# A change to a kernel

A Trainium2 kernel in raw Bass. Each change is traced through the code before it is run; then its result is given, and at the end why.

## The inputs

From the reference program:

~~~python
kernel_name = 'mk_gnn_resnorm_d2_gnn_r64_1c672e'
~~~

The reference program's inputs, by name, type and shape:

~~~text
x: float32 [50000, 128]
src: int32 [12500]
dst: int32 [12500]
L0_gnn_W1: float32 [128, 256]
L0_gnn_b1: float32 [256]
L0_gnn_W2: float32 [256, 128]
L0_gnn_b2: float32 [128]
L1_gnn_weight: float32 [4, 128, 128]
L1_gnn_w_ih: float32 [384, 128]
L1_gnn_w_hh: float32 [384, 128]
L1_gnn_b_ih: float32 [384]
L1_gnn_b_hh: float32 [384]
~~~

## The kernel

This version passes the check below. Parts that the changes do not touch are left out, as marked.

~~~python
import concourse.bass as bass
from concourse import mybir
from contextlib import ExitStack
def gcn_resnorm_ggnn_resnorm(
    nc: bass.Bass,
    x: bass.AP, src: bass.AP, dst: bass.AP,
    W1: bass.AP, b1: bass.AP, W2: bass.AP, b2: bass.AP,
    gw: bass.AP, w_ih: bass.AP, w_hh: bass.AP, b_ih: bass.AP, b_hh: bass.AP,
    out: bass.AP,
):
    f32 = mybir.dt.float32
    bf16 = mybir.dt.bfloat16
# ... lines 13 to 21 left out
    JD = 8
    DW = P * JD
    D = -(-N // DW)
# ... lines 25 to 41 left out
    def node_rows(t, e):
        return t[base(e):base(e) + DW, :].rearrange("(p j) f -> p j f", j=JD)
    def blocks_c(i):
        return min(JC, NT - i * JC)
# ... lines 46 to 63 left out
    def hop2(d, part):
        i, at = divmod(d - H2 - part, 2)
        return i if at == 0 and 0 <= i < NC else None
# ... lines 67 to 70 left out
    with ctx:
# ... lines 72 to 85 left out
        W12 = sb("W12", [P, P])
# ... lines 87 to 143 left out
        xT = sb("xT", [P, DW])
        xr = [sb(f"xr{i}", [P, JD, P]) for i in range(2)]
        z1 = sb("z1", [P, JD, P])
        xn = sb("xn", [P, JD, P])
        xf = sb("xf", [P, JD, P])
        vO = [sb(f"vO{i}", [P, JD, P]) for i in range(2)]
        stg = [sb(f"stg{i}", [P, JD, P]) for i in range(2)]
# ... lines 151 to 165 left out
        class Norm:
            def __init__(self, tag):
                self.st = sb("st" + tag, [P, JD, 6])
                self.ag = sb("ag" + tag, [P, JD, 2])
                self.rs = sb("rs" + tag, [P, JD])
                self.nm = sb("nm" + tag, [P, JD])
                self.stats = sem("stats_ready_" + tag)
                self.aggr = sem("aggr_ready_" + tag)
                self.rstd = sem("rstd_ready_" + tag)
                self.nmr = sem("nmr_ready_" + tag)
        ln1, ln2, lnG = Norm("1"), Norm("2"), Norm("G")
# ... lines 177 to 185 left out
        MU = bank("pM")
# ... lines 187 to 215 left out
        gated_ready = sem("gated_ready")
# ... lines 217 to 219 left out
        xT_ready = sem("xT_ready")
        zmm_filled = sem("zmm_filled")
# ... lines 222 to 224 left out
        xn_ready = sem("xn_ready")
        st_xn = sem("st_xn")
        x1_filled = sem("x1_filled")
        x1_ready = sem("x1_ready")
        t_filled = [sem(f"t{k}_filled") for k in range(1, 5)]
        e_ready = [sem(f"e{k}_ready") for k in range(1, 4)]
        st_stg = [sem("st_stg0"), sem("st_stg1")]
        ld_xf = sem("ld_xf")
        v_ready = sem("v_ready")
# ... lines 234 to 301 left out
        def _(sp):
# ... lines 303 to 306 left out
            def store_rows(d, k):
                e, n = (d if k == 1 else d - 1), stage(d, k)
                sp.wait_ge(e_ready[k - 1], e + 1)
# ... lines 310 to 313 left out
            def store_xn(e):
                sp.wait_ge(xn_ready, e + 1)
                sp.dma_start(node_rows(tx[0], e), xn[:, :, :]).then_inc(st_xn, 16)
            def store_out(e):
# ... lines 318 to 320 left out
                sp.dma_start(node_rows(out, e), vO[e % 2][:, :, :]).then_inc(st_out[e % 2], 16)
# ... lines 322 to 351 left out
            for d in range(D + 2):
                if 1 <= d <= D:
                    if d >= 2:
                        sp.wait_ge(v_ready, d - 1)
# ... lines 356 to 360 left out
                if i is not None:
                    sp.wait_ge(zD_ready, i + 1)
                    sp.dma_start(edge_rows(tz, NS, i * JC, blocks_c(i)), zD[:, 0:blocks_c(i), :]).then_inc(st_zD, 16)
                i = hop2(d, 0)
                if i is not None:
# ... lines 366 to 368 left out
                    sp.dma_start(zDr[:, 0:blocks_c(i), :], edge_rows(tz, NS, i * JC, blocks_c(i))).then_inc(ld_zD, 16)
# ... lines 370 to 372 left out
                    sp.dma_start(xdr[:, 0:blocks_c(i), :], edge_rows(xd_d, 0, i * JC, blocks_c(i))).then_inc(ld_xd, 16)
# ... lines 374 to 380 left out
                if i is not None:
                    sp.wait_ge(g_xd, 16 * (min(i * JC + JC, NT)))
                    sp.dma_start(edge_rows(xd_d, 0, i * JC, blocks_c(i)), xdA[i % 2][:, 0:blocks_c(i), :]).then_inc(st_xd[i % 2], 16)
                i = hop1(d)
                if i is not None:
                    sp.wait_ge(zs_ready, i + 1)
                    sp.dma_start(edge_rows(tz, 0, i * JC, blocks_c(i)), zs[:, 0:blocks_c(i), :]).then_inc(st_zs, 16)
# ... lines 388 to 391 left out
                i = hop2(d, 2)
                if i is not None:
                    sp.wait_ge(xn0_ready, i + 1)
                    sp.dma_start(edge_rows(tx[0], N, i * JC, blocks_c(i)), xn0[:, 0:blocks_c(i), :]).then_inc(st_xn0, 16)
# ... lines 396 to 416 left out
        def _(pool):
# ... lines 418 to 422 left out
            def rstd(ln, n, count, normed, before):
                pool.wait_ge(ln.aggr, n + 1)
# ... lines 425 to 449 left out
            def first_source(i):
                t, n = i * JC, blocks_c(i)
# ... lines 452 to 454 left out
                gather(recS, rec[:, :], srcI, t, n, s_recg, t)
                pool.wait_ge(m_filled, max(i - 1, 0))
                gather(xsA[i % 2], x[:, :], srcI, t, n, g_xs)
            def first_own(i):
                t, n = i * JC, blocks_c(i)
                pool.wait_ge(st_xd[i % 2], 16 * (i // 2))
                gather(xdA[i % 2], x[:, :], dstI, t, n, g_xd)
                pool.wait_ge(s_recg, 16 * (t + n))
                pool.wait_ge(g_xs, 16 * (t + n))
                nc.gpsimd.tensor_tensor(xsA[i % 2][:, 0:n, :], xsA[i % 2][:, 0:n, :],
                                        recS[:, t:t + n, 1].unsqueeze(2).broadcast_to([P, n, P]), ALU.mult).then_inc(ms_ready, 1)
                pool.wait_ge(g_xd, 16 * (t + n))
                pool.wait_ge(xddT_filled, max(i - 1, 0))
                nc.gpsimd.tensor_tensor(xddA[i % 2][:, 0:n, :], xdA[i % 2][:, 0:n, :],
                                        dinvD[:, t:t + n].unsqueeze(2).broadcast_to([P, n, P]), ALU.mult).then_inc(xdd_ready, 1)
            def second_rows(i):
                if i == 0:
                    pool.wait_ge(s_idx, 2)
                    pool.wait_ge(st_zs, 16 * NC)
                    pool.wait_ge(st_zD, 16 * NC)
                pool.wait_ge(m2_filled, i)
                gather(xs, tz[:, :], idxZ, i * JC, blocks_c(i), g_xs)
            def second_scaled(i):
                t, n = i * JC, blocks_c(i)
                pool.wait_ge(g_xs, 16 * (NT + t + n))
                nc.gpsimd.tensor_tensor(xs[:, 0:n, :], xs[:, 0:n, :],
                                        recS[:, t:t + n, 1].unsqueeze(2).broadcast_to([P, n, P]), ALU.mult).then_inc(ms_ready, 1)
            def kept(d, s):
                if d < SHARED or d >= D and s % 2 == 0 or d > D:
                    return
                n = step_no(d, s)
                h = x1T if s == 0 else hT[(d - s % 2) % 2]
                pool.wait_ge(z_ready, n + 1)
                pool.wait_ge(h_ready, n)
                nc.gpsimd.tensor_tensor(dS[:, :], zS[s % 2][:, :], h[:, :], ALU.mult).then_inc(zh_ready, 1)
            pool.wait_ge(s_const, 2)
            rstd(ln1, 0, JD, xn_ready, 0)
            pool.wait_ge(s_cols, 1)
            pool.wait_ge(s_recinit, 16)
            rec_scatter(0)
            for d in range(D + 2):
                i = hop2(d, 2)
                if i is not None:
                    rstd(lnG, i, blocks_c(i), xn0_ready, i)
                kept(d, 0)
                if d + 1 < D:
                    rstd(ln1, d + 1, JD, xn_ready, d + 1)
                kept(d, 1)
                if d < 4:
                    rec_scatter(3 * d + 1)
                    rec_scatter(3 * d + 2)
                if d == 4:
                    rec_scatter(3 * d + 1)
                i = hop1(d + 2)
                if i is not None:
                    first_source(i)
                i = hop2(d + 1, 0)
                if i is not None:
                    second_rows(i)
                kept(d, 2)
                if d >= 2:
                    rstd(ln2, d - 2, JD, o_ready, d - 2)
                if d < 4:
                    rec_scatter(3 * d + 3)
                i = hop1(d + 2)
                if i is not None:
                    first_own(i)
                i = hop2(d + 1, 0)
                if i is not None:
                    second_scaled(i)
                kept(d, 3)
            def scatter(g):
                pool.wait_ge(oE_ready, g + 1)
                if g == 0:
                    for a in range(2):
                        pool.wait_ge(st_out[a], 16 * ((D + 1 - a) // 2))
                for j in range(blocks_e(g)):
                    t = g * JE + j
                    nc.gpsimd.indirect_dma_start(
                        out=out[:, :], out_offset=bass.IndirectOffsetOnAxis(ap=scatI[:, t:t + 1], axis=0),
                        in_=group_rows(g)[:, j, :], in_offset=None, bounds_check=N - 1,
                        oob_is_err=False).then_inc(s_scat, 16)
            for l in range(LEVELS):
                if l == 0:
                    pool.wait_ge(m2_filled, NC)
                    pool.wait_ge(u2_ready, NC)
                    pool.wait_ge(st_xn, 16 * D)
                    pool.wait_ge(st_xn0, 16 * NC)
                else:
                    for a in range(2):
                        pool.wait_ge(st_stg[a], 16 * ((STAGED + 1 - a) // 2))
                        pool.wait_ge(st_edge[a], 16 * ((l * NG + 1 - a) // 2))
                for g in range(NG):
                    q = l * NG + g
                    if q >= 4:
                        pool.wait_ge(me_filled, q - 3)
                    gather(xsE[q % 4], tx[l][:, :], idxX, g * JE, blocks_e(g), g_edge[q % 4])
                    if l == LEVELS - 1 and g >= 11:
                        scatter(g - 11)
            for g in range(NG - 11, NG):
                scatter(g)
        @block.tensor
        def _(pe):
            def turn(to, rows, count, signal):
                for j in range(count):
                    ins = nc.tensor.transpose(to[:, j * P:(j + 1) * P], rows[:, j, :], ident[:, :])
                ins.then_inc(signal, 1)
            def back(to, cols, count, signal):
                for j in range(count):
                    ins = nc.tensor.transpose(to[:, j * P:(j + 1) * P], cols[:, j * P:(j + 1) * P], ident[:, :])
                ins.then_inc(signal, 1)
            def rows_by(to, left, right, count, signal):
                for j in range(count):
                    ins = nc.tensor.matmul(to[:, j * P:(j + 1) * P], left[:, j * P:(j + 1) * P], right[:, :],
                                           start=True, stop=True)
                ins.then_inc(signal, 1)
# ... lines 571 to 595 left out
            turn(MU, xr[0], JD, xt_filled)
            pe.wait_ge(s_wready, 1)
            pe.wait_ge(xT_ready, 1)
            rows_by(MU, xT, W12, JD, zmm_filled)
# ... lines 600 to 603 left out
            turn(MU, xr[1], JD, xt_filled)
# ... lines 605 to 610 left out
            pe.wait_ge(xn_ready, 1)
            pe.wait_ge(xT_ready, 2)
            turn(MU, xn, JD, x1_filled)
            def between(d, s):
                i = hop1(d)
                if s == 1 and i is not None:
# ... lines 617 to 619 left out
                    turn(MG, xsA[i % 2], blocks_c(i), m_filled)
                i = hop2(d, 0)
                if s == 1 and i is not None:
# ... lines 623 to 625 left out
                    elif i == 1:
# ... lines 627 to 629 left out
                    turn(MG, xs, blocks_c(i), m2_filled)
                i = hop2(d, 3)
                if s == 1 and i is not None:
                    pe.wait_ge(xn0_ready, i + 1)
                    if i + 1 < NC:
                        pe.wait_ge(g_ready, i + 2)
                    else:
                        pe.wait_ge(hE_ready, i)
                    turn(MG, xn0, blocks_c(i), xnT_filled)
            def after(d, s):
                i = hop1(d)
                if i is not None:
                    n = blocks_c(i)
                    if s == 1:
                        pe.wait_ge(mT_ready, i + 1)
                        rows_by(MG, mT, W12, n, zs_filled)
                    if s == 2:
                        pe.wait_ge(xdd_ready, i + 1)
                        pe.wait_ge(zs_ready, i + 1)
                        turn(MG, xddA[i % 2], n, xddT_filled)
                    if s == 3:
                        pe.wait_ge(self_ready, i + 1)
                        rows_by(MG, mT, W12, n, zD_filled)
                i = hop2(d, 0)
                if s == 2 and i is not None:
                    pe.wait_ge(agg_ready, NC + i + 1)
                    back(MG, agg[(NC + i) % 2], blocks_c(i), aggT_filled)
            def reset(d, s, h):
                n = step_no(d, s)
                if n:
                    pe.wait_ge(t_ready, n)
                    if (d, s) in ((0, 2), (1, 0), (D, 1), (D, 3)):
                        pe.wait_ge(z_ready, n)
                gate(U[s % 2], 0, h, r_filled)
            def new(d, s, h):
                n = step_no(d, s)
                if n:
                    pe.wait_ge(z_ready, n)
                gate(U[1 - s % 2], 2, h, n_filled)
            def update(d, s, h):
                pe.wait_ge(r_ready, step_no(d, s) + 1)
                gate(U[s % 2], 1, h, z_filled)
            for d in range(D + 2):
# ... lines 673 to 680 stand in the diff
                if d < D:
                    update(d, 0, x1T)
                    after(d, 0)
                if d >= 2:
# ... lines 685 to 691 stand in the diff
                    h = hT[(d - 1) % 2]
                    pe.wait_ge(h_ready, done(d - 1, 1))
                    reset(d, 1, h)
                    between(d, 1)
                    new(d, 1, h)
                    if d >= 2:
                        pe.wait_ge(v_ready, d - 1)
                    else:
                        pe.wait_ge(zadd_ready, d + 2)
                    back(MU, h, JD, t_filled[1])
                    update(d, 1, h)
                    after(d, 1)
                if d < D:
                    h = hT[d % 2]
                    pe.wait_ge(h_ready, done(d, 0))
                    reset(d, 2, h)
                    if d:
                        pe.wait_ge(e_ready[1], d)
                    else:
                        pe.wait_ge(zadd_ready, d + 2)
                    if d + 2 < D:
                        pe.wait_ge(ld_xr[d % 2], 16 * (d // 2 + 2))
                        turn(MU, xr[d % 2], JD, xt_filled)
                    new(d, 2, h)
                    update(d, 2, h)
                    if d + 2 < D:
                        pe.wait_ge(xT_ready, d + 3)
                    back(MU, h, JD, t_filled[0])
                    after(d, 2)
                if 1 <= d <= D:
# ... lines 722 to 748 stand in the diff
                if q >= 2:
                    pe.wait_ge(scan_ready, q - 1)
                else:
                    pe.wait_ge(hE_ready, NC)
                turn(MG[:, a * 512:(a + 1) * 512], xsE[q % 4], blocks_e(g), me_filled)
            def rows_of(q):
                g, a = q % NG, q % 2
                pe.wait_ge(h_ready, DENSE + q + 1)
                pe.wait_ge(t_ready, DENSE + q + 1)
                back(U[1][:, a * 512:(a + 1) * 512], hE[:, g * GS:g * GS + blocks_e(g) * P], blocks_e(g), te_filled)
            for l in range(LEVELS):
                sums(l * NG)
                for g in range(NG):
                    q, w = l * NG + g, blocks_e(g) * P
                    a = q % 2
                    h, m = hE[:, g * GS:g * GS + w], aggE[a][:, 0:w]
                    side = slice(a * 512, a * 512 + w)
                    pe.wait_ge(scan_ready, q + 1)
                    if q >= 2:
                        pe.wait_ge(z_ready, DENSE + q - 1)
                    else:
                        pe.wait_ge(t_ready, DENSE)
                    nc.tensor.matmul(U[0][:, side], whT[:, 0:P], h, start=True, stop=False)
                    nc.tensor.matmul(U[0][:, side], wlT[:, l, 0:P], m, start=False, stop=True).then_inc(r_filled, 1)
                    if q < 2:
                        pe.wait_ge(z_ready, DENSE)
                    elif q - 2 < (LEVELS - 1) * NG:
                        pe.wait_ge(ee_ready, q - 1)
                    else:
                        pe.wait_ge(vE_ready, q - 1 - (LEVELS - 1) * NG)
                    nc.tensor.matmul(U[1][:, side], whT[:, 2 * P:3 * P], h, start=True, stop=True).then_inc(n_filled, 1)
                    if q >= 2:
                        pe.wait_ge(in_ready, q - 1)
                    else:
                        pe.wait_ge(v_ready, D)
                    nc.tensor.matmul(MU[:, side], wlT[:, l, 2 * P:3 * P], m, start=True, stop=True).then_inc(in_filled, 1)
                    pe.wait_ge(r_ready, DENSE + q + 1)
                    nc.tensor.matmul(U[0][:, side], whT[:, P:2 * P], h, start=True, stop=False)
                    nc.tensor.matmul(U[0][:, side], wlT[:, l, P:2 * P], m, start=False, stop=True).then_inc(z_filled, 1)
                    if g == 0:
                        sums(q + 1)
                    else:
                        rows_of(q - 1)
                    if g + 2 < NG:
                        sums(q + 2)
                rows_of(l * NG + NG - 1)
        @block.scalar
        def _(act):
            def sigmoid(to, of, bias):
                return nc.scalar.activation(to, of, ACT.Sigmoid, bias=bias)
            def reset(d, s):
                n = step_no(d, s)
                act.wait_ge(r_filled, n + 1)
                before = n - (1 if (d, s) in ((0, 2), (1, 0), (D, 1), (D, 3)) else 2)
                if before >= 0:
                    act.wait_ge(h_ready, before + 1)
                sigmoid(rS[s % 2][:, :], U[s % 2][:, :], brz[:, 0:1]).then_inc(r_ready, 1)
            def tanh(d, s):
                act.wait_ge(t_ready, step_no(d, s) + 1)
                nc.scalar.activation(rS[s % 2][:, :], rS[s % 2][:, :], ACT.Tanh, bias=b3[:, 0, 2:3]).then_inc(tanh_ready, 1)
# ... lines 809 to 814 stand in the diff
                if e:
                    act.wait_ge(zmm_filled, e)
                nc.scalar.activation(xT[:, :], MU[:, :], ACT.Identity).then_inc(xT_ready, 1)
            def sig(e):
                act.wait_ge(zadd_ready, e + 1)
                nc.scalar.activation(z1[:, :, :], z1[:, :, :], ACT.Sigmoid).then_inc(sig_ready, 1)
            def norm1(e, part):
                if part == 0:
                    act.wait_ge(ln1.nmr, e + 1)
                    if e:
                        act.wait_ge(st_xn, 16 * e)
                        act.wait_ge(x1_filled, e)
                for j in range(part * 4, part * 4 + 4):
                    ins = nc.scalar.activation(xn[:, j, :], z1[:, j, :], ACT.Identity,
                                               scale=ln1.rs[:, j:j + 1], bias=ln1.nm[:, j:j + 1])
                if part == 1:
                    ins.then_inc(xn_ready, 1)
            def x1(e):
                act.wait_ge(x1_filled, e + 1)
                if e:
                    act.wait_ge(h_ready, done(e - 1, 0))
                nc.scalar.activation(x1T[:, :], MU[:, :], ACT.Identity).then_inc(x1_ready, 1)
            def staged(d, k):
                e, n = (d if k == 1 else d - 1), stage(d, k)
                act.wait_ge(t_filled[k - 1], e + 1)
                if n >= 2:
                    act.wait_ge(st_stg[n % 2], 16 * (n // 2))
                nc.scalar.activation(flat(stg[n % 2][:, :, :]), MU[:, :], ACT.Identity).then_inc(e_ready[k - 1], 1)
            def norm2(e, part):
                if part == 0:
                    act.wait_ge(ln2.nmr, e + 1)
                v = vO[e % 2]
                for j in range(part * 4, part * 4 + 4):
                    ins = nc.scalar.activation(v[:, j, :], v[:, j, :], ACT.Identity,
                                               scale=ln2.rs[:, j:j + 1], bias=ln2.nm[:, j:j + 1])
                if part == 1:
                    ins.then_inc(o_ready, 1)
            def norm_g(i, part):
                n = blocks_c(i)
                if part == 0:
                    act.wait_ge(lnG.nmr, i + 1)
                    if i:
                        act.wait_ge(st_xn0, 16 * i)
                        act.wait_ge(xnT_filled, i)
                for j in range(part * n // 2, (part + 1) * n // 2):
                    ins = nc.scalar.activation(xn0[:, j, :], z0[:, j, :], ACT.Identity,
                                               scale=lnG.rs[:, j:j + 1], bias=lnG.nm[:, j:j + 1])
                if part == 1:
                    ins.then_inc(xn0_ready, 1)
            turned(0)
            sig(0)
            turned(1)
            norm1(0, 0)
            norm1(0, 1)
            x1(0)
# ... lines 870 to 882 stand in the diff
                if i is not None:
                    act.wait_ge(m_filled, i + 1)
                    if i:
                        act.wait_ge(zD_filled, i)
                    w = blocks_c(i) * P
                    nc.scalar.activation(mT[:, 0:w], MG[:, 0:w], ACT.Identity).then_inc(mT_ready, 1)
                i = hop2(d, 3)
                if i is not None:
                    act.wait_ge(xnT_filled, i + 1)
                    if i == 0:
                        for a in range(2):
# ... lines 894 to 902 stand in the diff
                    update(d, 1)
                i = hop2(d, 1)
                if i is not None:
# ... lines 906 to 939 stand in the diff
                act.wait_ge(te_filled, q + 1)
                if q >= 2:
                    act.wait_ge(st_edge[a], 16 * (q // 2))
                else:
                    act.wait_ge(st_stg[0], 16 * ((STAGED + 1) // 2))
                nc.scalar.activation(flat(stE[a][:, 0:blocks_e(g), :]), U[1][:, a * 512:a * 512 + w],
                                     ACT.Identity).then_inc(ee_ready, 1)
            def deviations(k):
                act.wait_ge(epsE_ready, k + 1)
                if k:
                    act.wait_ge(rsE_ready, k)
                n = batch_blocks(k)
                nc.scalar.activation(sdE[:, 0:n], agE[:, 0:n, 1], ACT.Sqrt).then_inc(sdE_ready, 1)
            def last_norm(g):
                k, j0 = batch_of(g)
                act.wait_ge(nmE_ready, k + 1)
                v = group_rows(g)
                for j in range(blocks_e(g)):
                    ins = nc.scalar.activation(v[:, j, :], v[:, j, :], ACT.Identity,
                                               scale=rsE[k % 2][:, j0 + j:j0 + j + 1], bias=nmE[k % 2][:, j0 + j:j0 + j + 1])
                ins.then_inc(oE_ready, 1)
            for l in range(LEVELS):
                for g in range(NG):
                    q, w = l * NG + g, blocks_e(g) * P
                    a = q % 2
                    act.wait_ge(r_filled, DENSE + q + 1)
                    act.wait_ge(h_ready, DENSE + max(q - 1, 0))
                    sigmoid(rE[a][:, 0:w], U[0][:, a * 512:a * 512 + w], brz[:, 0:1]).then_inc(r_ready, 1)
                    act.wait_ge(in_ready, q + 1)
                    nc.scalar.activation(rE[a][:, 0:w], rE[a][:, 0:w], ACT.Tanh, bias=b3[:, 0, 2:3]).then_inc(tanh_ready, 1)
                    act.wait_ge(z_filled, DENSE + q + 1)
                    if q >= 2:
                        act.wait_ge(gated_ready, DENSE + q - 1)
                    sigmoid(zE[a][:, 0:w], U[0][:, a * 512:a * 512 + w], brz[:, 1:2]).then_inc(z_ready, 1)
                    if l < LEVELS - 1:
                        if g:
                            out_of(q - 1)
                        continue
# ... lines 978 to 990 left out
        def _(dve):
# ... lines 992 to 1016 left out
            V.tensor_copy(W12[:, :], MG[:, 0:P])
# ... lines 1018 to 1022 left out
            def stats(ln, n, rows, j0, j1, total):
                for j in range(j0, j1):
                    ins = V.bn_stats(ln.st[:, j, :], rows[:, j, :])
                if j1 == total:
                    ins.then_inc(ln.stats, 1)
            def aggr(ln, n, count):
                dve.wait_ge(ln.stats, n + 1)
                if n:
                    dve.wait_ge(ln.nmr, n)
                for j in range(count):
                    ins = V.bn_aggr(ln.ag[:, j, :], ln.st[:, j, :])
                ins.then_inc(ln.aggr, 1)
            def zadd(e):
                dve.wait_ge(zmm_filled, e + 1)
                if e:
                    dve.wait_ge(xn_ready, e)
                V.tensor_tensor(z1[:, :, :], MU[:, :].rearrange("p (j f) -> p j f", j=JD),
                                cb2_bc[:, :].unsqueeze(1).broadcast_to([P, JD, P]), ALU.add).then_inc(zadd_ready, 1)
            def u(e):
                dve.wait_ge(sig_ready, e + 1)
                V.tensor_tensor(z1[:, :, :], z1[:, :, :], xr[e % 2][:, :, :], ALU.add).then_inc(u_ready, 1)
            def stats1(e):
                dve.wait_ge(u_ready, e + 1)
                stats(ln1, e, z1, 0, JD, JD)
# ... lines 1047 to 1052 left out
            def new_state(e, k, between=None):
# ... lines 1054 to 1056 left out
                h, to, new, z = x1T if k == 0 else hT[e % 2], hT[e % 2], rS[s % 2], zS[s % 2]
                dve.wait_ge(tanh_ready, n + 1)
                if d >= SHARED:
                    dve.wait_ge(z_ready, n + 1)
                    V.scalar_tensor_tensor(out=new[:, :], in0=z[:, :], scalar=1.0, in1=new[:, :],
                                           op0=ALU.subtract, op1=ALU.mult).then_inc(gated_ready, 1)
                    if between is not None:
                        between()
                    dve.wait_ge(gated_ready, n + 1)
                    dve.wait_ge(zh_ready, shared_no(n))
                else:
                    if n:
                        dve.wait_ge(h_ready, n)
                    V.tensor_tensor(dS[:, :], h[:, :], new[:, :], ALU.subtract).then_inc(diff_ready, 1)
                    if between is not None:
# ... lines 1072 to 1074 left out
                    V.tensor_tensor(dS[:, :], dS[:, :], z[:, :], ALU.mult).then_inc(gated_ready, 1)
                    dve.wait_ge(gated_ready, n + 1)
                if k:
                    dve.wait_ge(t_filled[k - 1], e + 1)
                elif e >= 2:
                    dve.wait_ge(t_filled[3], e - 1)
                V.tensor_tensor(to[:, :], dS[:, :], new[:, :], ALU.subtract if d >= SHARED else ALU.add).then_inc(h_ready, 1)
            def residual(e):
# ... lines 1083 to 1086 left out
                V.scalar_tensor_tensor(out=flat(vO[e % 2][:, :, :]), in0=flat(xf[:, :, :]), scalar=2.0, in1=MU[:, :],
                                       op0=ALU.mult, op1=ALU.add).then_inc(v_ready, 1)
# ... lines 1089 to 1130 left out
            def segment(i, number, of, first):
                w, to = blocks_c(i) * P, agg[number % 2]
# ... lines 1133 to 1140 left out
            def zs_rows(i):
                n = blocks_c(i)
# ... lines 1143 to 1147 left out
            def own(i):
                w = blocks_c(i) * P
# ... lines 1150 to 1153 left out
            def zD_rows(i):
# ... lines 1155 to 1157 left out
                for j in range(blocks_c(i)):
# ... lines 1159 to 1162 left out
            def second_sum(i):
                dve.wait_ge(m2_filled, i + 1)
                if i >= 2:
                    dve.wait_ge(aggT_filled, i - 1)
                elif i == 0:
                    dve.wait_ge(self_ready, NC)
                segment(i, NC + i, MG, i * JC * P)
            def second_self(i):
                dve.wait_ge(aggT_filled, i + 1)
                dve.wait_ge(ld_zD, 16 * (i + 1))
                if i:
                    dve.wait_ge(xn0_ready, i)
                else:
                    dve.wait_ge(st_zD, 16 * NC)
                for j in range(blocks_c(i)):
                    t = i * JC + j
                    ins = V.scalar_tensor_tensor(out=z0[:, j, :], in0=zDr[:, j, :], scalar=dinvD[:, t:t + 1],
                                                 in1=MG[:, j * P:(j + 1) * P], op0=ALU.mult, op1=ALU.add)
                ins.then_inc(g_ready, 1)
            def second_bias(i):
                dve.wait_ge(g_ready, i + 1)
                for j in range(blocks_c(i)):
                    t = i * JC + j
                    ins = V.scalar_tensor_tensor(out=z0[:, j, :], in0=z0[:, j, :], scalar=dinvD[:, t:t + 1],
                                                 in1=b2_bc[:, :], op0=ALU.mult, op1=ALU.add)
                ins.then_inc(gb_ready, 1)
            def second_add(i):
                n = blocks_c(i)
                dve.wait_ge(sig2_ready, i + 1)
                dve.wait_ge(ld_xd, 16 * (i + 1))
                V.tensor_tensor(z0[:, 0:n, :], z0[:, 0:n, :], xdr[:, 0:n, :], ALU.add).then_inc(u2_ready, 1)
            def second_stats(i):
                dve.wait_ge(u2_ready, i + 1)
                stats(lnG, i, z0, 0, blocks_c(i), blocks_c(i))
            edges_runs()
            zadd(0)
            edges_carried()
            u(0)
            stats1(0)
            aggr(ln1, 0, JD)
# ... lines 1203 to 1214 stand in the diff
                if d < D:
                    new_state(d, 0, (lambda: residual(d - 2)) if d >= 2 else None)
# ... lines 1217 to 1236 stand in the diff
                if d < D:
                    gates_in(d, 2)
                i = hop1(d)
                if i is not None:
                    zs_rows(i)
# ... lines 1242 to 1257 stand in the diff
                if i is not None:
                    own(i)
# ... lines 1260 to 1269 stand in the diff
                g, a, w = q % NG, q % 2, blocks_e(q % NG) * P
                dve.wait_ge(me_filled, q + 1)
                if q >= 2:
                    dve.wait_ge(z_filled, DENSE + q - 1)
                else:
                    dve.wait_ge(aggT_filled, NC)
                if q:
                    dve.wait_ge(scan_ready, q)
                start = 0.0 if g == 0 else aggE[1 - a][:, GS - 1:GS]
                V.tensor_tensor_scan(aggE[a][:, 0:w], contB[:, g * GS:g * GS + w], MG[:, a * 512:a * 512 + w], start,
                                     ALU.mult, ALU.add).then_inc(scan_ready, 1)
            def last_rows(g):
                q, w = (LEVELS - 1) * NG + g, blocks_e(g) * P
                dve.wait_ge(te_filled, q + 1)
                dve.wait_ge(ld_xnE[g % 2], 16 * (g // 2 + 1))
                V.scalar_tensor_tensor(out=hE[:, g * GS:g * GS + w], in0=flat(xnE[g % 2][:, 0:blocks_e(g), :]),
                                       scalar=2.0, in1=U[1][:, q % 2 * 512:q % 2 * 512 + w],
                                       op0=ALU.mult, op1=ALU.add).then_inc(vE_ready, 1)
            def last_stats(g):
                (k, j0), v = batch_of(g), group_rows(g)
                dve.wait_ge(vE_ready, g + 1)
                for j in range(blocks_e(g)):
                    ins = V.bn_stats(stE_[:, j0 + j, :], v[:, j, :])
                if g != BE[k][-1]:
                    return
                ins.then_inc(statsE_ready, 1)
                dve.wait_ge(statsE_ready, k + 1)
                if k:
                    dve.wait_ge(sdE_ready, k)
                n = batch_blocks(k)
                for j in range(n):
                    ins = V.bn_aggr(agE[:, j, :], stE_[:, j, :])
                ins.then_inc(varE_ready, 1)
                dve.wait_ge(varE_ready, k + 1)
                V.tensor_scalar(agE[:, 0:n, 1], agE[:, 0:n, 1], EPS, None, ALU.add).then_inc(epsE_ready, 1)
            def last_scale(k):
                n = batch_blocks(k)
                dve.wait_ge(sdE_ready, k + 1)
# ... lines 1308 to 1318 left out
            for l in range(LEVELS):
                scan(l * NG)
                for g in range(NG):
# ... lines 1322 to 1330 left out
                    V.tensor_tensor(rE[a][:, 0:w], rE[a][:, 0:w], MU[:, a * 512:a * 512 + w], ALU.add).then_inc(in_ready, 1)
# ... lines 1332 to 1339 left out
                    V.tensor_tensor(dE[a][:, 0:w], dE[a][:, 0:w], zE[a][:, 0:w], ALU.mult).then_inc(gated_ready, 1)
                    dve.wait_ge(gated_ready, n + 1)
# ... lines 1342 to 1371 left out
~~~

## The check

Each version is built for the chip and then run in the instruction-level simulator with its race detector on. The run must end, and the outputs must be finite and agree with the reference within bounds. A version can fail by a data race, a semaphore race, a deadlock, NaN or inf, wrong values, a read of memory that it has not written, or a refusal by the build. The simulator fills memory that was never written with NaN and refuses most reads of bytes that still belong to an earlier tile.

## Change 1, to the kernel above

~~~diff
--- before.py
+++ after.py
@@ -673,8 +673,8 @@
                 if d < D:
                     pe.wait_ge(x1_ready, d + 1)
                     reset(d, 0, x1T)
-                if d == 0:
-                    pe.wait_ge(xT_ready, 2)
+                if d + 1 < D:
+                    pe.wait_ge(xT_ready, d + 2)
                     rows_by(MU, xT, W12, JD, zmm_filled)
                 if d < D:
                     new(d, 0, x1T)
@@ -685,7 +685,7 @@
                     pe.wait_ge(h_ready, done(d - 2, 3))
                     if d + 1 < D:
                         pe.wait_ge(zadd_ready, d + 2)
-                    else:
+                    elif d >= D:
                         pe.wait_ge(e_ready[2], d - 1)
                     back(MU, hT[d % 2], JD, t_filled[3])
                 if 1 <= d <= D:
@@ -722,27 +722,22 @@
                     h = hT[(d - 1) % 2]
                     pe.wait_ge(h_ready, done(d - 1, 2))
                     reset(d, 3, h)
-                if d + 1 < D:
-                    pe.wait_ge(xn_ready, d + 2)
-                    pe.wait_ge(e_ready[0], d + 1)
-                    turn(MU, xn, JD, x1_filled)
-                if 1 <= d <= D:
-                    new(d, 3, h)
-                    if d + 1 < D:
-                        pe.wait_ge(x1_ready, d + 2)
-                    elif d < D:
+                    if d < D:
                         pe.wait_ge(e_ready[0], d + 1)
                     else:
                         pe.wait_ge(e_ready[1], d)
                     back(MU, h, JD, t_filled[2])
-                    update(d, 3, h)
-                    after(d, 3)
-                if d + 2 < D:
+                    new(d, 3, h)
+                if d + 1 < D:
+                    pe.wait_ge(xn_ready, d + 2)
                     if d:
                         pe.wait_ge(e_ready[2], d)
                     else:
-                        pe.wait_ge(x1_ready, 2)
-                    rows_by(MU, xT, W12, JD, zmm_filled)
+                        pe.wait_ge(e_ready[0], 1)
+                    turn(MU, xn, JD, x1_filled)
+                if 1 <= d <= D:
+                    update(d, 3, h)
+                    after(d, 3)
             def sums(q):
                 g, a = q % NG, q % 2
                 pe.wait_ge(g_edge[q % 4], edge_gathered(q))
@@ -809,6 +804,8 @@
             def update(d, s):
                 n = step_no(d, s)
                 act.wait_ge(z_filled, n + 1)
+                if n:
+                    act.wait_ge(gated_ready, n)
                 sigmoid(zS[s % 2][:, :], U[s % 2][:, :], brz[:, 1:2]).then_inc(z_ready, 1)
             def turned(e):
                 act.wait_ge(xt_filled, e + 1)
@@ -870,13 +867,16 @@
             for d in range(D + 2):
                 if d < D:
                     reset(d, 0)
-                if d == 0:
-                    sig(1)
+                if d >= 3:
+                    norm2(d - 3, 0)
+                if d + 1 < D:
+                    sig(d + 1)
                 if d < D:
                     tanh(d, 0)
                     update(d, 0)
-                if d >= 3:
-                    norm2(d - 3, 1)
+                i = hop2(d, 2)
+                if i is not None:
+                    norm_g(i, 0)
                 if 1 <= d <= D:
                     reset(d, 1)
                 i = hop1(d)
@@ -894,9 +894,8 @@
                             act.wait_ge(st_xd[a], 16 * ((NC + 1 - a) // 2))
                     w = blocks_c(i) * P
                     nc.scalar.activation(hE[:, i * JC * P:i * JC * P + w], MG[:, 0:w], ACT.Identity).then_inc(hE_ready, 1)
-                i = hop2(d, 2)
-                if i is not None:
-                    norm_g(i, 0)
+                if d >= 3:
+                    norm2(d - 3, 1)
                 if 1 <= d <= D:
                     tanh(d, 1)
                     staged(d, 2)
@@ -906,34 +905,30 @@
                     act.wait_ge(gb_ready, i + 1)
                     n = blocks_c(i)
                     nc.scalar.activation(z0[:, 0:n, :], z0[:, 0:n, :], ACT.Sigmoid).then_inc(sig2_ready, 1)
-                if d + 1 < D:
-                    norm1(d + 1, 0)
+                i = hop2(d, 2)
+                if i is not None:
+                    norm_g(i, 1)
                 if d < D:
                     reset(d, 2)
                 if d + 2 < D:
                     turned(d + 2)
+                if d + 1 < D:
+                    norm1(d + 1, 0)
                 if d < D:
                     tanh(d, 2)
                     update(d, 2)
+                    staged(d, 1)
                 if d + 1 < D:
                     norm1(d + 1, 1)
-                if d < D:
-                    staged(d, 1)
                 if 1 <= d <= D:
                     reset(d, 3)
+                    staged(d, 3)
+                    tanh(d, 3)
                 if d + 1 < D:
                     x1(d + 1)
-                i = hop2(d, 2)
-                if i is not None:
-                    norm_g(i, 1)
                 if 1 <= d <= D:
-                    tanh(d, 3)
-                    staged(d, 3)
                     update(d, 3)
-                if d >= 2:
-                    norm2(d - 2, 0)
-                if d + 2 < D:
-                    sig(d + 2)
+            norm2(D - 1, 0)
             norm2(D - 1, 1)
             def out_of(q):
                 g, a, w = q % NG, q % 2, blocks_e(q % NG) * P
@@ -1203,12 +1198,10 @@
             edges_degrees()
             edges_columns()
             for d in range(D + 2):
-                if d == 0:
-                    zadd(1)
+                if d + 1 < D:
+                    zadd(d + 1)
                 if d < D:
                     gates_in(d, 0)
-                if d + 1 < D:
-                    u(d + 1)
                 i = hop1(d - 1)
                 if i is not None:
                     zD_rows(i)
@@ -1217,20 +1210,21 @@
                 elif d >= 2:
                     residual(d - 2)
                 if d + 1 < D:
-                    stats1(d + 1)
-                    aggr(ln1, d + 1, JD)
+                    u(d + 1)
                 i = hop2(d, 1)
                 if i is not None:
                     second_bias(i)
+                i = hop2(d, 2)
+                if i is not None:
+                    aggr(lnG, i, blocks_c(i))
                 if 1 <= d <= D:
                     gates_in(d, 1)
-                if d >= 2:
-                    dve.wait_ge(v_ready, d - 1)
-                    stats(ln2, d - 2, vO[d % 2], 0, JD, JD)
+                if d + 1 < D:
+                    stats1(d + 1)
                 if 1 <= d <= D:
                     new_state(d - 1, 2)
-                if d >= 2:
-                    aggr(ln2, d - 2, JD)
+                if d + 1 < D:
+                    aggr(ln1, d + 1, JD)
                 i = hop2(d, 0)
                 if i is not None:
                     second_sum(i)
@@ -1242,16 +1236,17 @@
                 i = hop2(d, 1)
                 if i is not None:
                     second_add(i)
-                    second_stats(i)
+                if d >= 2:
+                    dve.wait_ge(v_ready, d - 1)
+                    stats(ln2, d - 2, vO[d % 2], 0, JD // 2, JD)
                 if d < D:
                     new_state(d, 1)
                 i = hop1(d)
                 if i is not None:
                     dve.wait_ge(mT_ready, i + 1)
                     segment(i, i, mT, i * JC * P)
-                i = hop2(d, 1)
-                if i is not None:
-                    aggr(lnG, i, blocks_c(i))
+                if d >= 2:
+                    stats(ln2, d - 2, vO[d % 2], JD // 2, JD, JD)
                 if 1 <= d <= D:
                     gates_in(d, 3)
                 i = hop1(d)
@@ -1260,10 +1255,13 @@
                 i = hop2(d, 0)
                 if i is not None:
                     second_self(i)
+                i = hop2(d, 1)
+                if i is not None:
+                    second_stats(i)
                 if 1 <= d <= D:
                     new_state(d - 1, 3)
-                if d + 2 < D:
-                    zadd(d + 2)
+                if d >= 2:
+                    aggr(ln2, d - 2, JD)
                 if d == H1 + NC - 1:
                     tables()
             def scan(q):
~~~

### Trace

1. Hunks in diff order.
 - PE top: `rows_by(MU, xT, W12)` now runs for every `d + 1 < D`, after `xT_ready >= d + 2` (MU, xT, `zmm_filled`).
 - PE `back(... t_filled[3])`: the wait on `e_ready[2]` now applies only for `d >= D` (MU).
 - PE tail: `t_filled[2]` back moves before `new(d, 3)`; the turn of xn follows it, and the tail `rows_by` is gone (MU, `e_ready[0..2]`).
 - ACT `update`: adds a wait `gated_ready >= n` (zS).
 - ACT loop: `norm2(d-3, 0)`, `sig(d + 1)`, `norm_g` halves, `norm1` halves, `staged(d, 1)`, `staged(d, 3)` and `x1` move; `norm2(D - 1, 0)` goes after the loop.
 - DVE top: `zadd(d + 1)` at the head; `u(d + 1)` goes after `new_state(d, 0)`.
 - DVE middle: `aggr(lnG)` moves from `hop2(d, 1)` to `hop2(d, 2)`; `stats1` goes after `gates_in(d, 1)`; `aggr(ln1, d + 1)` goes after `new_state(d - 1, 2)`; ln2 stats are split in two.
 - DVE tail: `second_stats` after `second_self`; `aggr(ln2, d - 2)` after `new_state(d - 1, 3)`.
 - Pool and SP are unchanged.

2. MU at d = 0. Does the new `rows_by` overwrite data still read? The previous writer is the pre-loop `turn(MU, xn)`, read by `x1(0)`; PE waits `x1_ready >= 1` first. Then `zmm_filled` = 2, `zadd(1)` gives `zadd_ready` = 2, which PE waits for before `turn(MU, xr[0])`. `turned(2)` gives `xT_ready` = 3, and the t_filled[0] back waits for that. The x1 turn waits `e_ready[0] >= 1`. Closed.

3. MU at d = 1. `x1_ready >= 2`, then `rows_by` makes `zmm_filled` = 3. The t_filled[1] back waits `zadd_ready >= 3`, met by `zadd(2)` at the head of DVE trip 1. The xr turn waits `e_ready[1] >= 1`, the t_filled[2] back waits `e_ready[0] >= 2`, the xn turn waits `e_ready[2] >= 1`. Each names the last reader of MU.

4. MU at d = D - 1, where the t_filled[3] back has no immediate wait. No `rows_by` runs in that trip, so the previous MU contents are the xn turn of trip D - 2, read by `x1(D - 1)`. `pe.wait_ge(x1_ready, d + 1)` at the trip's head covers it. At d = D the wait is `e_ready[2] >= D - 1`, covering `staged(D - 1, 3)`; at D + 1 it is D, covering `staged(D, 3)`. Closed.

5. xT: `turned(d + 2)` waits `zmm_filled >= d + 2`, which is the `rows_by` at the head of the same trip. No overwrite before the read. z1: `zadd(d + 1)` waits `xn_ready >= d + 1`, so `norm1(d)` has finished. Closed.

6. ACT `update` with `gated_ready >= n`: step n - 1 must have gated before sigmoid n. DVE gating of step n - 1 needs tanh n - 1 and z n - 1, both earlier on ACT. On its own this adds no cycle.

7. z0 and lnG. `second_self(i)` waits `xn0_ready >= i`, produced by `norm_g(i - 1, 1)` in the same trip, before ACT's `reset(d, 2)`. `second_stats(i)` comes one trip after `aggr(lnG, i - 1)` on DVE. The buffers hold.

8. Pool's order against DVE's moved `aggr(ln1)`. Pool in trip d runs `kept(d, 0)`, then `rstd(ln1, d + 1, ...)`, then `kept(d, 1)`. `rstd` begins with `pool.wait_ge(ln.aggr, n + 1)`, hence `aggr_ready_1 >= d + 2`. `kept(d, 1)` issues the multiply with `.then_inc(zh_ready, 1)` for d >= SHARED.
 DVE in trip d now runs `new_state(d - 1, 2)` and only then `aggr(ln1, d + 1, JD)`. State k = 2 of e = d - 1 is step (d, 1), as the neighbouring `gates_in(d, 1)` and PE's `done(d - 1, 1)`/`done(d - 1, 2)` waits agree. For d >= SHARED it executes `dve.wait_ge(zh_ready, shared_no(n))`.
 Can DVE get past that wait? The increment for step (d, 1) comes only from `kept(d, 1)`, issued on Pool after the `rstd` wait. `aggr_ready_1` reaches d + 2 only by this trip's `aggr`: one increment per call, `aggr(ln1, 0)` before the loop and `aggr(ln1, d' + 1)` per trip, so d + 1 on entering trip d. Pool waits for DVE and DVE for Pool. Before the change `aggr(ln1, d + 1)` stood before `new_state(d - 1, 2)`, so Pool could advance.

9. Does the cycle depend on a hidden constant? It needs a d with SHARED <= d and d + 1 < D. The value of SHARED is left out. The same pattern is therefore tested at later places.

10. ln2: Pool runs `kept(d, 2)`, `rstd(ln2, d - 2, ...)`, later `kept(d, 3)`. DVE now runs `new_state(d - 1, 3)`, step (d, 3), before `aggr(ln2, d - 2, JD)`. Step (d, 3) waits for the `zh_ready` of `kept(d, 3)`, behind the `rstd` wait for `aggr_ready_2 >= d - 1`. On entering trip d that count is d - 2. Same cycle, and it reaches d = D, since `kept(D, 3)` is not skipped (`d >= D and s % 2 == 0` is false for s = 3). It exists for every SHARED <= D, and the special clause for `d >= D` in `kept` only makes sense if SHARED <= D.

11. lnG: Pool's trip begins with `rstd(lnG, i, ...)` at `hop2(d, 2)`, before `kept(d, 0)`. DVE's `aggr(lnG, i)` now follows `new_state(d, 0)` in that trip, where a shared step waits for `kept(d, 0)`. This is a third cycle wherever such a d lies in SHARED .. D - 1; H2 is left out, so it is only likely.

12. Could trips before SHARED fail otherwise? There `new_state` takes the branch without `zh_ready`, so Pool's delayed `rstd` is served. `norm1(d + 1, 0)` waits for ln1's nmr, and `aggr(ln1)` needs only `stats1`, `u` and `sig(d + 1)`, all earlier. `norm2(d - 3, 0)` uses a normalisation whose `aggr` ran at the end of trip d - 1. The staging order k = 2, 1, 3 is kept. The hidden SP waits (store_out, ld_xr) cannot be checked; no printed line shows a race.

13. Weighing: the ln1 cycle comes first, at the first shared trip with d >= 1 and d + 1 < D; the ln2 cycle backs it up to d = D. Both are fixed by queue order and hold on every schedule. The rewritten MU handoffs appear sound. The forecast is that Pool and DVE block each other for ever, Pool on `aggr_ready_1` and DVE on `zh_ready`.

Verdict before the run: it deadlocks (chance of passing: 3 in 100).

### Result

The version deadlocked.

~~~text
DeadlockException: Deadlock detected!
simulate(): machine quiescent with 21 timeline(s) still parked — deadlock:
  Core 0: PL waits for DVE, DVE waits for PL.
  Core 0: PL is stuck at I-2826 (EventSemaphore, just before kernel.py:427): aggr_ready_1 (Sem101) is 18 and must be >= 19. DVE I-20795 (BNStatsAggregate, kernel.py:1028) would add 1, but comes 10 instructions after I-20784, where DVE is stuck; 30 more instructions would add to it.
  Core 0: DVE is stuck at I-20784 (EventSemaphore, just before kernel.py:1076): zh_ready (Sem140) is 1 and must be >= 2. PL I-2835 (TensorTe
~~~

## Trying a fix

Step 8 found this: `aggr_ready_1` 18 against 19 is Pool's `rstd(ln1, ...)` at d = 17, and `zh_ready` 1 against 2 is DVE's `new_state(d - 1, 2)`. The message is cut there. Pool must take DVE's new order, also for the pairs of steps 10 and 11.

~~~diff
--- before.py
+++ after.py
@@ -494,11 +494,11 @@
             rec_scatter(0)
             for d in range(D + 2):
+                kept(d, 0)
                 i = hop2(d, 2)
                 if i is not None:
                     rstd(lnG, i, blocks_c(i), xn0_ready, i)
-                kept(d, 0)
+                kept(d, 1)
                 if d + 1 < D:
                     rstd(ln1, d + 1, JD, xn_ready, d + 1)
-                kept(d, 1)
                 if d < 4:
                     rec_scatter(3 * d + 1)
@@ -513,6 +513,4 @@
                     second_rows(i)
                 kept(d, 2)
-                if d >= 2:
-                    rstd(ln2, d - 2, JD, o_ready, d - 2)
                 if d < 4:
                     rec_scatter(3 * d + 3)
@@ -524,4 +522,6 @@
                     second_scaled(i)
                 kept(d, 3)
+                if d >= 2:
+                    rstd(ln2, d - 2, JD, o_ready, d - 2)
             def scatter(g):
                 pool.wait_ge(oE_ready, g + 1)
~~~

Pool now issues each `kept` before the `rstd` whose `aggr` DVE runs after the matching `new_state`, so all three cycles open. The `rstd` calls keep their mutual order. `norm_g`, `norm1` and `norm2` come after the needed updates on ACT. The new risk is ln2's `rstd` standing behind `first_own`, whose waits reach left-out SP lines; a race in the shared trips or the tail, hidden until now, is also possible. Chance of passing: 84 in 100.

The patched version passed the check.

The pass confirms that Pool's order against DVE's was the fault, and that the left-out SP lines behind `first_own` bring no new cycle here; the patched version was not run on a chip. The patch cures it and keeps the change whole. In Pool's queue ln2's `rstd` now also stands behind `first_own`, `second_scaled` and `kept(d, 3)`. The lnG and ln2 hunks were not tested alone, so no run shows either to be necessary.

## Why change 1 failed

The rule comes from the code and the message: each engine runs its own stream in order, and neither stream can pass its wait. In the passing kernel `aggr(ln1)` stood before `new_state(d - 1, 2)`, so the same Pool order was safe.

A chip would hang too (not run): the Trainium skill's hang page lists unsatisfiable semaphore waits as a cause.

The trace in hindsight. The forecast was right, by the right cause, and step 8 decided it.

The doubt of step 9, resting on the unprinted SHARED, is settled: a shared trip with d + 1 < D exists, and `zh_ready` at 1 makes 17 the likely first.

The ln2 cycle of step 10 follows from printed lines, but the failing run never reached it. Step 11 rested on the left-out H2; Pool reached `rstd(ln1)` in trip 17, so no `rstd(lnG)` blocked it there, and that cycle could only come later. The patched version has neither, since its Pool order puts the `kept` that DVE needs before each `rstd`. Step 12 says too little of `aggr(ln1)`: by the printed code it also waits for the previous round's `ln.nmr`, and it now stands behind `new_state(d - 1, 2)`. Before SHARED this closes no cycle. The pass also shows that the MU handoffs of steps 2 to 4 hold in the simulator.

To carry over. When a change moves a producer such as `aggr` later on one in-order engine, list the waits it now stands behind, and check that the engine supplying them does not first wait for that same producer, directly or through another engine. Check the trips where a branch such as `d >= SHARED` adds a wait, not only the first ones.
